# A change to a kernel

A Trainium2 kernel in raw Bass. Each change is traced through the code before it is run; then its result is given, and at the end why.

## The inputs

From the reference program:

~~~python
kernel_name = 'mk_gnn_resnorm_d1_gnn_r32_1c1727'
_drawn_inputs = setup_inputs
def setup_inputs(seed: int=0):
    np.random.seed(seed)
    _w = jnp.asarray
    def _rec_inputs():
        import jax
        import jax.numpy as jnp
        _gk = jax.random.key(seed)
        x = -0.001812 + 1 * jax.random.normal(jax.random.fold_in(_gk, 1), (3125, 32), jnp.float32)
        _s = jax.random.randint(jax.random.fold_in(_gk, 2), (25000,), 0, 3125, jnp.int32)
        _d = jax.random.randint(jax.random.fold_in(_gk, 3), (25000,), 0, 3125, jnp.int32)
        _loop = jnp.arange(3125, dtype=jnp.int32)
        src = jnp.concatenate([_s, _d, _loop])
        dst = jnp.concatenate([_d, _s, _loop])
        _o = jnp.argsort(dst, stable=True)
        src = src[_o]
        dst = dst[_o]
        edge_attr_10 = jax.random.uniform(jax.random.fold_in(_gk, 12), (53125, 10), jnp.float32, 0.0, 0.999998)
        edge_attr_3 = 0.00158508 + 0.999651 * jax.random.normal(jax.random.fold_in(_gk, 13), (53125, 3), jnp.float32)
        edge_weight = jax.random.uniform(jax.random.fold_in(_gk, 14), (53125,), jnp.float32, 0.0, 0.999997)
        return (x, src, dst, edge_attr_10, edge_attr_3, edge_weight)
    x, src, dst, edge_attr_10, edge_attr_3, edge_weight = _rec_inputs()
    def _L0_gnn_setup():
        import jax, jax.numpy as jnp
        import numpy as np
        SQRT3 = 3.0 ** 0.5
        def _mlp(emb, w1, w2):
            h = jax.nn.relu(emb @ w1 / jnp.sqrt(jnp.float32(w1.shape[0])))
            return h @ w2 / jnp.sqrt(jnp.float32(w2.shape[0]))
        key = jax.random.key(seed)
        ks = jax.random.split(key, 10)
        N, E = (10000, 5000)
        x = jax.random.normal(ks[0], (N, 32), jnp.float32)
        edge_src = jax.random.randint(ks[1], (E,), 0, N)
        edge_dst = jax.random.randint(ks[2], (E,), 0, N)
        edge_vec = jax.random.normal(ks[3], (E, 3), jnp.float32)
        emb = jax.random.uniform(ks[4], (E, 10), jnp.float32)
        norm = jax.random.uniform(ks[5], (E,), jnp.float32)
        fc1_w1 = jax.random.normal(ks[6], (10, 16), jnp.float32)
        fc1_w2 = jax.random.normal(ks[7], (16, 512), jnp.float32)
        fc2_w1 = jax.random.normal(ks[8], (10, 16), jnp.float32)
        fc2_w2 = jax.random.normal(ks[9], (16, 384), jnp.float32)
        return dict(x=x, edge_src=edge_src, edge_dst=edge_dst, edge_vec=edge_vec, emb=emb, norm=norm, num_nodes=N, fc1_w1=fc1_w1, fc1_w2=fc1_w2, fc2_w1=fc2_w1, fc2_w2=fc2_w2)
    _L0_gnn_all = _L0_gnn_setup()
    _L0_gnn_in = {k: v for k, v in _L0_gnn_all.items() if k in ('fc1_w1', 'fc1_w2', 'fc2_w1', 'fc2_w2')}
    del _L0_gnn_all
    return {'x': x, 'src': src, 'dst': dst, 'edge_attr_10': edge_attr_10, 'edge_attr_3': edge_attr_3, 'edge_weight': edge_weight, 'L0_gnn_fc1_w1': _L0_gnn_in['fc1_w1'], 'L0_gnn_fc1_w2': _L0_gnn_in['fc1_w2'], 'L0_gnn_fc2_w1': _L0_gnn_in['fc2_w1'], 'L0_gnn_fc2_w2': _L0_gnn_in['fc2_w2']}
def setup_inputs(seed=0):
    import zlib
    import numpy as np
    out = dict(_drawn_inputs(seed))
    spreads = {}
    factors = {}
    for name, (base, spread) in spreads.items():
        noise = np.random.default_rng([zlib.crc32(name.encode()), seed]).standard_normal(out[name].shape)
        drawn = base * np.exp(spread * noise) if base else spread * noise
        out[name] = jnp.asarray(drawn.astype(out[name].dtype))
    for name, factor in factors.items():
        out[name] = (out[name] * factor).astype(out[name].dtype)
    return out
~~~

## The kernel

This version passes the check below. Parts that the changes do not touch are left out, as marked.

~~~python
import math
from contextlib import ExitStack
import concourse.bass as bass
from concourse import mybir
F32 = mybir.dt.float32
BF16 = mybir.dt.bfloat16
I32 = mybir.dt.int32
ALU = mybir.AluOpType
ACT = mybir.ActivationFunctionType
AX = mybir.AxisListType
N = 3125
E = 53125
D = 32
TE = 128
T = 4
BE = TE * T
NB = -(-E // BE)
EP = NB * BE
TILES = NB * T
WIN = 42
PARTS = 3
OH = 10
P = 125
NT = N // P
OC = 40
HID = 10
SB = 12
# ... lines 28 to 38 stand in the diff
            return ctx.enter_context(nc.sbuf_tensor(name, shape, dt))
# ... lines 40 to 53 stand in the diff
        of_group = sb("of_group", [128, 4])
        of_part = sb("of_part", [128, 4])
        sum_m = sb("sum_m", [128, 4, 8])
        rep_m = sb("rep_m", [128, 4, 16, 8], BF16)
        less = [sb(f"less{n}", [128, 128], BF16) for n in range(2)]
        w_first = sb("w_first", [96, 2, 128], BF16)
# ... lines 60 to 82 stand in the diff
        e_part = sb("e_part", [SB * HID, PARTS, BE], BF16)
        fe_r = [sb(f"fe{n}", [128, T, 4, 32]) for n in range(2)]
        along_r = [sb(f"along{n}", [128, T, 3, 16]) for n in range(2)]
        f_r = [sb(f"f{n}", [128, BE]) for n in range(2)]
# ... lines 87 to 90 left out
        u_r = [sb(f"u{n}", [128, BE]) for n in range(2)]
        v_s = sb("v_s", [128, BE], BF16)
        m1 = sb("m1", [128, T, 4, 16])
        m2 = sb("m2", [128, T, 2, 16])
# ... lines 95 to 101 stand in the diff
        at = [20 * T * OC]
        def early(rows, size):
            first = at[0]
            at[0] += size
            assert at[0] <= NB * T * OC
# ... lines 107 to 120 stand in the diff
        xd = sb("xd", [128, T, D])
        dst_w = sb("dst_w", [128, T])
        eo_s = z_s[:, 0, 0:T * D].rearrange("p (t d) -> p t d", t=T)
        oh_w = z_s[:, 1:3, :].rearrange("p a e -> p (a e)")[:, 0:T * P].rearrange("p (t m) -> p t m", t=T)
# ... lines 125 to 129 left out
        ps = ctx.enter_context(nc.psum_tensor("ps", [128, 8, 512], F32))
        f_ps = ps[:, 4, :]
        s2_ps = ps[:, 5, :]
        h1_ps = ps[:, 5, :]
        rows_ps = ps[:, 4, 0:T * D].rearrange("p (t d) -> p t d", t=T)
# ... lines 135 to 147 stand in the diff
        nodes_loaded = sem("nodes_loaded")
        pool_consts = sem("pool_consts")
        zeroed = sem("zeroed")
        acc_zeroed = sem("acc_zeroed")
# ... lines 152 to 154 left out
        misfit_parts = sem("misfit_parts")
        misfit_sum = sem("misfit_sum")
# ... lines 157 to 161 left out
        x_part_ready = sem("x_part_ready")
        x_rest_ready = sem("x_rest_ready")
        x_stored = sem("x_stored")
        weights_ready = sem("weights_ready")
        place_ready = sem("place_ready")
# ... lines 167 to 172 left out
        e_loaded = sem("e_loaded")
        e_part_ready = sem("e_part_ready")
# ... lines 175 to 182 stand in the diff
        fe_copied = sem("fe_copied")
        directed = sem("directed")
        along_done = sem("along_done")
        f_turned = sem("f_turned")
        f_copied = sem("f_copied")
# ... lines 188 to 198 left out
        u_ready = sem("u_ready")
# ... lines 200 to 207 left out
        ohs_ready = sem("ohs_ready")
        node_done = sem("node_done")
# ... lines 210 to 224 left out
        def real(m):
            return 0 <= m < NB
        STEPS = range(-5, NB + 1)
        @block.sync
        def _(sp):
            def load_window(m):
# ... lines 231 to 238 stand in the diff
                    sp.wait_ge(h2_done, m - 2)
                for first in (0, 32, 64):
                    sp.dma_start(emb_r[m % 3][first:first + PARTS * HID], e_dram[:, m * HID:m * HID + HID, :]
                                 ).then_inc(emb_loaded[m % 3], 16)
            def load_super(q):
                rows = min(SB, NB - SB * q) * HID
                if q >= 1:
                    sp.wait_ge(e_part_ready, PARTS * q)
                sp.dma_start(e_in[0:rows], emb[SB * HID * q:SB * HID * q + rows, :]).then_inc(e_loaded, 16)
            def store_super(q):
                rows = min(SB, NB - SB * q) * HID
                sp.wait_ge(e_part_ready, PARTS * (q + 1))
                sp.dma_start(e_dram[:, SB * HID * q:SB * HID * q + rows, :].rearrange("n r e -> r n e"), e_part[0:rows]
                             ).then_inc(e_stored, 16)
            sp.dma_start(src_i[:, 0:TA], src_t[:, 0:TA]).then_inc(src_loaded, 16)
            sp.dma_start(xt_s, xp.rearrange("(p m) c -> p m c", p=P)).then_inc(xt_loaded, 16)
            load_super(0)
            sp.dma_start(bases[:], bases_row).then_inc(bases_loaded, 16)
            sp.dma_start(w1_s, w1).then_inc(weights_loaded, 16)
# ... lines 258 to 269 stand in the diff
            load_window(2)
            load_emb(1)
            load_window(3)
# ... lines 273 to 278 stand in the diff
                    sp.dma_start(xt_n[:], xt).then_inc(nodes_loaded, 16)
# ... lines 280 to 283 left out
                if i >= 6 and i % SB == 6 and i // SB + 1 < SUPERS:
# ... lines 285 to 290 stand in the diff
            sp.wait_ge(stored, 32)
        @block.gpsimd
        def _(pool):
            def gather(m, first, end):
# ... lines 295 to 328 left out
            def directions(m):
# ... lines 330 to 332 left out
                pool.wait_ge(rows_copied, m + 1)
# ... lines 334 to 338 left out
                nc.gpsimd.tensor_tensor(along_r[m % 2][:], fe[:, :, 1:4, 0:16], r, ALU.mult)
                nc.gpsimd.tensor_tensor(fe[:, :, 1:4, 16:32], fe[:, :, 0:1, 0:16].to_broadcast([128, T, 3, 16]), r,
                                        ALU.mult).then_inc(directed, 1)
            nc.gpsimd.memset(no_rows[:], 0.0).then_inc(zeroed, 1)
# ... lines 343 to 352 stand in the diff
            gather(0, 0, 2)
# ... lines 354 to 398 left out
        def _(act):
            def tanhs(k):
# ... lines 401 to 410 stand in the diff
                    act.wait_ge(g_done, m - 1)
                nc.scalar.copy(f_r[m % 2][:], f_ps).then_inc(f_copied, 1)
            def copy_u(k):
# ... lines 414 to 416 left out
                nc.scalar.copy(u_r[k % 2][:], s2_ps).then_inc(u_ready, 1)
# ... lines 418 to 423 left out
            def copy_rows(m):
                act.wait_ge(rows_done, m + 1)
                if m >= 2:
# ... lines 427 to 437 stand in the diff
            def hidden_1(m):
# ... lines 439 to 441 left out
                nc.scalar.activation(h1_r[m % 2][:], h1_ps, ACT.Relu, scale=1.0 / math.sqrt(10.0)).then_inc(h1_ready, 1)
            def hidden_2(m):
# ... lines 444 to 446 left out
                nc.scalar.activation(h2_r[m % 3][:], h2_ps, ACT.Relu, scale=1.0 / math.sqrt(10.0)).then_inc(h2_ready, 1)
            def part_of_emb(q, n):
# ... lines 449 to 455 left out
                nc.scalar.copy(e_part[0:rows, n, :], (e_in if n == 0 else e_rest)[0:rows]).then_inc(e_part_ready, 1)
            def later_emb(i):
                if i >= 3 and i % SB == 3 and i // SB + 1 < SUPERS:
# ... lines 459 to 467 stand in the diff
            nc.scalar.activation(nrm_t[:, 0:TA], n2_t[:, 0:TA], ACT.Sqrt).then_inc(norm_ready, 1)
            for n in range(PARTS):
                if n == 0:
# ... lines 471 to 477 stand in the diff
            act.dma_start(e_dram[:, 0:SB * HID, :].rearrange("n r e -> r n e"), e_part[0:SB * HID]).then_inc(e_stored, 16)
# ... lines 479 to 481 left out
            for first in (0, 32, 64):
                act.dma_start(emb_r[0][first:first + PARTS * HID], e_dram[:, 0:HID, :]).then_inc(emb_loaded[0], 16)
            for i in STEPS:
# ... lines 485 to 494 left out
                if real(i + 3):
# ... lines 496 to 501 stand in the diff
                    part_of_v(i, 2)
                if real(i - 3):
                    tanhs(i - 3)
                if real(i - 1):
# ... lines 506 to 522 stand in the diff
                nc.scalar.activation(sq[:, first:end, :], yn[:, first:end, :], ACT.Square).then_inc(squared, 1)
            act.wait_ge(var_ready, 1)
            nc.scalar.activation(st[:, 2, :], st[:, 1, :], ACT.Sqrt).then_inc(std_ready, 1)
            first, end = HALVES[1]
            act.wait_ge(y_ready, 2)
            act.dma_start(out.rearrange("(p m) d -> p m d", p=P)[:, first:end, :], yn[0:P, first:end, :]).then_inc(stored, 16)
        @block.vector
        def _(dve):
            setup = [0]
            def link(ins):
# ... lines 533 to 545 stand in the diff
                    dve.wait_ge(vect_loaded, 16 if first == 0 else 32)
                    return nc.vector.tensor_tensor(r4[:, part, 1:4], vt[:, part], vt[:, part], ALU.mult)
                if step == 1:
                    return nc.vector.tensor_reduce(n2_t[:, part], r4[:, part, 1:4], AX.X, ALU.add)
                if step == 2:
                    dve.wait_ge(norm_ready, 1 if first == 0 else 2)
# ... lines 552 to 560 left out
                return nc.vector.tensor_tensor(r4[:, part, 1:4], vt[:, part],
                                               inv_t[:, part].unsqueeze(2).to_broadcast([128, end - first, 3]), ALU.mult)
            nc.vector.memset(warm[:], 1.0).then_inc(warm_set, 1)
# ... lines 564 to 593 stand in the diff
            dve.wait_ge(misfit_sum, 1)
            nc.vector.tensor_copy(misfits[:], ps[0:1, 7, 0:1]).then_inc(misfits_ready, 1)
            link(nc.vector.tensor_tensor(w1_s, w1_s, w_first[:], ALU.subtract))
            link(nc.vector.tensor_copy(w1_mid, w1_s))
            nc.vector.tensor_copy(w_first[32:64], w1_mid[32:64]).then_inc(weights_ready, 1)
            nc.vector.tensor_tensor(w_first[64:96], w1_s[64:96], w1_mid[64:96], ALU.subtract).then_inc(weights_ready, 1)
# ... lines 600 to 606 stand in the diff
            link(nc.vector.tensor_reduce(of_group[:], ident[:].rearrange("p (g c) -> p g c", g=4), AX.X, ALU.add))
            link(nc.vector.tensor_reduce(of_part[:], ident[:].rearrange("p (g n c) -> p n g c", g=4, n=4), AX.XY, ALU.add))
            nc.vector.tensor_scalar(less[1][:], ident[:], of_part[:, 2:3], -1.0, ALU.mult, ALU.mult).then_inc(rep_step, 1)
# ... lines 610 to 612 left out
            nc.vector.tensor_scalar(less[0][:], ident[:], of_part[:, 1:2], -1.0, ALU.mult, ALU.mult).then_inc(rep_step, 1)
            for g in range(4):
                link(nc.vector.tensor_scalar(sel_g[:, g, :], sel_w[:], of_group[:, g:g + 1], of_part[:, 0:1], ALU.mult, ALU.mult))
                nc.vector.tensor_copy(rep_m[:, g], sel_g[:, g, :].unsqueeze(1).to_broadcast([128, 16, 8])).then_inc(rep_step, 1)
            def late_constants():
# ... lines 618 to 623 stand in the diff
                dve.wait_ge(g_done, m + 1)
                dve.wait_ge(h1_ready, m + 1)
                nc.vector.tensor_tensor(p_s[:], ps[:, 0:4, :], h1_r[m % 2][:].unsqueeze(1).to_broadcast([128, 4, BE]),
                                        ALU.mult).then_inc(p_done, 1)
# ... lines 628 to 631 left out
            def accumulate(k, base):
                dve.wait_ge(node_done, k + 1)
                if k == 0:
                    dve.wait_ge(acc_zeroed, 1)
# ... lines 636 to 677 left out
            for i in STEPS:
# ... lines 679 to 684 left out
                if real(i - 5):
                    base = base_of(i - 5)
# ... lines 687 to 692 left out
                if real(i - 4):
# ... lines 694 to 701 stand in the diff
                    if i == at_step:
# ... lines 703 to 717 left out
            base = base_of(a)
# ... lines 719 to 722 left out
            base = base_of(b)
# ... lines 724 to 727 left out
            for k in (c, d):
                base = base_of(k)
# ... lines 730 to 735 stand in the diff
                    nc.vector.tensor_copy(dst_w[:], dst_f[:, bass.ds(i * T, T)]).then_inc(fb_step, 1)
                    nc.vector.tensor_copy(eo_s, eo_all[:, bass.ds(i, 1), :, 8:OC].rearrange("p b t d -> p (b t) d")
                                          ).then_inc(fb_step, 1)
                    dve.wait_ge(fb_step, i * (2 + 2 * NT) + 3)
                    dve.sem_inc(fb_turn, 1)
                    with dve.Fori(0, NT) as m:
                        nc.vector.tensor_tensor(oh_w, iota[:].unsqueeze(1).to_broadcast([128, T, P]),
                                                dst_w[:].unsqueeze(2).to_broadcast([128, T, P]), ALU.is_equal).then_inc(fb_oh, 1)
                        dve.wait_ge(fb_oh, i * NT + m + 1)
                        nc.vector.tensor_scalar(dst_w[:], dst_w[:], -float(P), None, ALU.add).then_inc(fb_step, 1)
                        dve.wait_ge(fb_mm, i * NT + m + 1)
# ... lines 747 to 771 left out
            nc.vector.tensor_scalar(st[:, 1, :], st[:, 5, :], 1.0 / D, EPS, ALU.mult, ALU.add).then_inc(var_ready, 1)
# ... lines 773 to 778 left out
            for first, end in HALVES:
                nc.vector.tensor_tensor(yn[:, first:end, :], yn[:, first:end, :],
                                        st[:, 3, first:end].unsqueeze(2).to_broadcast([128, end - first, D]),
# ... lines 782 to 801 stand in the diff
                last.then_inc(f_turned, 1)
            def sum_1(m):
# ... lines 804 to 809 left out
                for g in range(4):
                    last = nc.tensor.matmul(v_ps[32 * g:32 * g + 32], sum_m[:].rearrange("p n c -> p (n c)"), p_s[:, g, :],
                                            start=True, stop=True)
                last.then_inc(s1_step, 1)
# ... lines 814 to 816 left out
            def sum_2(k):
                pe.wait_ge(z_done, k + 1)
                if k == 0:
                    pe.wait_ge(weights_ready, 4)
                    pe.wait_ge(consts_ready, 3)
                pe.wait_ge(h1_ready, min(k + 3, NB))
                for g in range(4):
                    last = nc.tensor.matmul(s2_ps[32 * g:32 * g + 32], w_z[:, min(g, 1), :], z_s[:, g, :],
                                            start=True, stop=True)
                last.then_inc(s2_done, 1)
# ... lines 827 to 837 stand in the diff
                pe.wait_ge(p_done, min(k + 2, NB))
                pe.wait_ge(v_step, 3 * k + 3)
                for g in range(4):
                    last = nc.tensor.matmul(ps[:, g, :], rep_m[32 * g:32 * g + 32, g].rearrange("p j c -> p (j c)"), v_s[32 * g:32 * g + 32],
                                            start=True, stop=True)
                last.then_inc(rep_done, 1)
            def rows(m):
                pe.wait_ge(window_loaded[m % 3], 16 * (m // 3 + 1))
                pe.wait_ge(oht_copied, m + 1)
                if m == 1:
                    pe.wait_ge(rows_copied, 1)
# ... lines 849 to 857 stand in the diff
                bank = 0 if k == NB - 1 else 7
# ... lines 859 to 862 left out
                for t in range(T):
                    last = nc.tensor.transpose(ps[:, bank, TE * t:TE * t + TE], u_r[k % 2][:, TE * t:TE * t + TE], ident[:])
                last.then_inc(tr_done, 1)
# ... lines 866 to 875 left out
            def first_layer(m):
                pe.wait_ge(f_copied, m + 1)
                if m >= 2:
                    pe.wait_ge(z_done, m - 1)
                for g in range(4):
                    last = nc.tensor.matmul(ps[:, g, :], w_f[32 * g:32 * g + 32], f_r[m % 2][32 * g:32 * g + 32],
                                            start=True, stop=True)
                last.then_inc(g_done, 1)
# ... lines 884 to 890 stand in the diff
            def nodes_themselves():
                pe.wait_ge(nodes_loaded, 16)
                for h in range(2):
                    for g in range(4):
                        nc.tensor.matmul(ps[32 * g:32 * g + 32, 2 + h, 0:CHUNK // 2], centre[32 * g:32 * g + 32],
# ... lines 896 to 902 stand in the diff
                    hidden_2(i)
                if real(i):
# ... lines 905 to 910 stand in the diff
                    misfits_of_all()
# ... lines 912 to 918 left out
                    less_part(i, 0)
# ... lines 920 to 926 stand in the diff
                    sum_2(i - 1)
# ... lines 928 to 941 left out
            with pe.If(flag):
                with pe.Fori(0, NB) as i:
                    with pe.Fori(0, NT) as m:
                        pe.wait_ge(fb_oh, i * NT + m + 1)
                        for t in range(T):
                            last = nc.tensor.matmul(ps[0:D, 0, 0:P], eo_s[:, t, :], oh_w[:, t, :],
# ... lines 948 to 952 left out
            for h in range(2):
                for g in range(4):
                    first = g * CHUNK + h * CHUNK // 2
                    last = nc.tensor.matmul(ps[32 * g:32 * g + 32, 2 + h, 0:CHUNK // 2], centre[:],
                                            acc[:, first:first + CHUNK // 2], start=False, stop=True)
            last.then_inc(nodes_summed, 1)
def kernel(x, src, dst, edge_attr_10, edge_attr_3, edge_weight,
# ... lines 960 to 974 left out
    xp = np.concatenate([s, v[:, :, 0], v[:, :, 1], v[:, :, 2]], axis=1)
    src_p, dst_p = padded(src, 0), padded(dst, dst[-1])
    vec_p, wgt_p = padded(edge_attr_3, 1.0), padded(edge_weight, 0.0)
    base = dst_p[::BE]
    w1 = np.zeros((3, 32, 2, 128), w11.dtype)
    w1[:, 0:PARTS * HID, 0] = np.tile(np.repeat(w11, 8, axis=1), (PARTS, 1))
    w1[:, 0:PARTS * HID, 1] = np.tile(np.repeat(w21, 8, axis=1), (PARTS, 1))
    kinds = w12.reshape(16, 4, 16, 8).transpose(1, 2, 0, 3).reshape(4, 16, 128)
    w2a = np.zeros((4, 2, 16, 2, 128), w12.dtype)
# ... lines 984 to 987 left out
    w2b = np.zeros((128, 2, 4, 8), w22.dtype)
    for n, kind in enumerate((2, 0, 4)):
        w2b[:, 0, n], w2b[:, 1, n] = second[kind], second[kind + 1]
# ... lines 991 to 997 stand in the diff
    for name, a in given.items():
        a = np.ascontiguousarray(a)
# ... lines 1000 to 1005 left out
~~~

## The check

Each version is built for the chip and then run in the instruction-level simulator with its race detector on. The run must end, and the outputs must be finite and agree with the reference within bounds. A version can fail by a data race, a semaphore race, a deadlock, NaN or inf, wrong values, a read of memory that it has not written, or a refusal by the build. The simulator fills memory that was never written with NaN and refuses most reads of bytes that still belong to an earlier tile.

## Change 1, to the kernel above

~~~diff
--- before.py
+++ after.py
@@ -28,11 +28,13 @@
 SUPERS = -(-NB // SB)
 CHUNK = 32 * NT
 CA = 16
+CB = 4
+KP = 5
 TA = CA * T
 HALVES = ((0, 13), (13, NT))
 SQRT3 = math.sqrt(3.0)
 EPS = 1e-5
-def program(nc, xp, xt, src_t, dst_t, base_t, bases_row, emb, vec_t, wgt, w1, w2a, w2b, out):
+def program(nc, xp, xt, src_t, dst_t, dst_rows, base_col, bases_row, emb, vec_t, wgt, w1, w2a, w2b, out):
     ctx = ExitStack()
     with ctx:
         def sb(name, shape, dt=F32):
@@ -40,14 +42,17 @@
         def sem(name):
             return ctx.enter_context(nc.semaphore(name))
         ident = sb("ident", [128, 128])
-        ident_h = sb("ident_h", [128, 128], BF16)
         ones = sb("ones", [128, 1])
         warm = sb("warm", [128, 1])
         warmed = sb("warmed", [128, 1])
         iota_i = sb("iota_i", [128, P], I32)
         iota = sb("iota", [128, P])
-        rank_i = sb("rank_i", [128, WIN], I32)
-        rank = sb("rank", [128, WIN], BF16)
+        rank_i = sb("rank_i", [KP, WIN, PARTS], I32)
+        rank = sb("rank", [KP, WIN, PARTS])
+        rank_c = sb("rank_c", [KP, WIN, PARTS])
+        rank_high = sb("rank_high", [KP, WIN, PARTS], BF16)
+        spread_s = sb("spread_s", [KP, WIN, PARTS])
+        spread = sb("spread", [KP, WIN, PARTS], BF16)
         strip_sum = sb("strip_sum", [128, D])
         sel_w = sb("sel_w", [128, 8])
         sel_g = sb("sel_g", [128, 4, 8])
@@ -60,23 +65,24 @@
         w_f = sb("w_f", [128, 128])
         w_z = sb("w_z", [128, 2, D])
         no_rows = sb("no_rows", [WIN, PARTS, D], BF16)
+        place_r = [sb(f"place{n}", [KP, CB * BE], BF16) for n in range(3)]
         src_i = sb("src_i", [128, TILES], I32)
         dst_i = sb("dst_i", [128, TILES], I32)
         dst_f = sb("dst_f", [128, TILES])
-        base_i = sb("base_i", [128, NB], I32)
-        base_f = sb("base_f", [128, NB])
+        base_i = sb("base_i", [NB, 1], I32)
+        base_f = sb("base_f", [NB, 1])
         bases = sb("bases", [1, NB], I32)
-        place = sb("place", [128, TILES], BF16)
         wgt_s = sb("wgt_s", [128, TILES])
         r4 = sb("r4", [128, TILES, 4])
         ext = sb("ext", [128, 1])
         misfits = sb("misfits", [1, 1], I32)
         e_dram = nc.dram_tensor("e_dram", (PARTS, NB * HID, BE), BF16, kind="Internal").ap()
-        x_dram = nc.dram_tensor("x_dram", (PARTS, N + WIN, D), BF16, kind="Internal").ap()
+        x_dram = nc.dram_tensor("x_dram", (N + WIN, PARTS, D), BF16, kind="Internal").ap()
+        place_dram = nc.dram_tensor("place_dram", (KP, NB * BE), BF16, kind="Internal").ap()
         xs_r = [sb(f"xs{n}", [128, T, D]) for n in range(4)]
-        window_r = [sb(f"window{n}", [WIN, PARTS, D], BF16) for n in range(3)]
-        oh_r = [sb(f"oh{n}", [128, T, WIN], BF16) for n in range(OH)]
-        oht_r = [sb(f"oht{n}", [WIN, BE], BF16) for n in range(2)]
+        window_r = [sb(f"window{n}", [WIN * PARTS, D], BF16) for n in range(3)]
+        ohs_r = [sb(f"ohs{n}", [128, T, WIN]) for n in range(OH)]
+        oht_r = [sb(f"oht{n}", [WIN * PARTS, BE], BF16) for n in range(2)]
         emb_r = [sb(f"emb{n}", [96, BE], BF16) for n in range(3)]
         e_in = sb("e_in", [SB * HID, BE])
         e_rest = sb("e_rest", [SB * HID, BE])
@@ -95,7 +101,6 @@
         gsc = sb("gsc", [128, T, 16])
         m4 = sb("m4", [128, T, 3, 8])
         m5_r = [sb(f"m5_{n}", [128, T, 3, 8]) for n in range(2)]
-        ohs_r = [sb(f"ohs{n}", [128, T, WIN]) for n in range(2)]
         acc = sb("acc", [128, 4 * CHUNK])
         eo_all = sb("eo_all", [128, NB, T, OC])
         late = eo_all[:].rearrange("p b t c -> p (b t c)")
@@ -107,14 +112,17 @@
             return late[0:rows, first:first + size]
         xt_s = early(P, NT * D).rearrange("p (m c) -> p m c", m=NT)
         x_rest = early(P, NT * D).rearrange("p (m c) -> p m c", m=NT)
-        x_part = early(P, PARTS * NT * D // 2).bitcast(BF16).rearrange("p (n m c) -> p n m c", n=PARTS, m=NT)
+        x_part = early(P, PARTS * NT * D // 2).bitcast(BF16).rearrange("p (m n c) -> p m n c", n=PARTS, m=NT)
         vt = early(128, 3 * TILES).rearrange("p (e k) -> p e k", k=3)
         n2_t = early(128, TILES)
         nrm_t = early(128, TILES)
         inv_t = early(128, TILES)
         tmp_t = early(128, TILES)
-        place_f = early(128, TILES)
-        bad = early(128, TILES)
+        dst_row_i = early(NB, BE).bitcast(I32)
+        place_f = early(NB, BE)
+        place_sq = early(NB, BE)
+        bad = early(NB, BE)
+        place_part = early(NB, KP * BE // 2).bitcast(BF16).rearrange("p (n e) -> p n e", n=KP)
         w1_s = early(96, 2 * 128).rearrange("p (n c) -> p n c", n=2)
         w1_mid = early(96, 128).bitcast(BF16).rearrange("p (n c) -> p n c", n=2)
         w2a_s = early(128, 2 * 128).rearrange("p (n c) -> p n c", n=2)
@@ -135,13 +143,19 @@
         h2_ps = ps[:, 6, :]
         v_ps = ps[:, 7, :]
         node_ps = ps[:, 6, 0:WIN]
-        oht_ps = ps[0:WIN, 6, :].bitcast(BF16)[:, 0:BE]
+        oht_ps = ps[0:WIN * PARTS, 6, :]
+        ohs_ps = ps[:, 4, T * D:T * D + T * WIN].rearrange("p (t m) -> p t m", t=T)
         turned_ps = ps[:, 7, :]
         last_ps = ps[:, 0, :]
         src_loaded = sem("src_loaded")
         xt_loaded = sem("xt_loaded")
         vect_loaded = sem("vect_loaded")
         dst_loaded = sem("dst_loaded")
+        dst_rows_loaded = sem("dst_rows_loaded")
+        place_loaded = [sem(f"place_loaded{n}") for n in range(3)]
+        place_stored = sem("place_stored")
+        place_step = sem("place_step")
+        spread_ready = sem("spread_ready")
         bases_loaded = sem("bases_loaded")
         weights_loaded = sem("weights_loaded")
         wgt_loaded = sem("wgt_loaded")
@@ -175,8 +189,8 @@
         e_rest_ready = sem("e_rest_ready")
         e_stored = sem("e_stored")
         emb_zeroed = sem("emb_zeroed")
-        oh_made = sem("oh_made")
-        oht_turned = sem("oht_turned")
+        oht_spread = sem("oht_spread")
+        ohs_spread = sem("ohs_spread")
         oht_copied = sem("oht_copied")
         rows_done = sem("rows_done")
         rows_copied = sem("rows_copied")
@@ -231,8 +245,13 @@
                 if m >= 3:
                     sp.wait_ge(rows_done, m - 2)
                 base = sp.value_load(bases[0:1, m:m + 1], min_val=0, max_val=N - 1)
-                sp.dma_start(window_r[m % 3][:], x_dram[:, bass.ds(base, WIN), :].rearrange("n m c -> m n c")
+                sp.dma_start(window_r[m % 3][:], x_dram[bass.ds(base, WIN), :, :].rearrange("m n c -> (m n) c")
                              ).then_inc(window_loaded[m % 3], 16)
+            def load_places(q):
+                if q >= 3:
+                    sp.wait_ge(ohs_spread, CB * (q - 2))
+                    sp.wait_ge(oht_spread, CB * (q - 2))
+                sp.dma_start(place_r[q % 3][:], place_dram[:, q * CB * BE:(q + 1) * CB * BE]).then_inc(place_loaded[q % 3], 16)
             def load_emb(m):
                 sp.wait_ge(e_stored, 16 * (m // SB + 1))
                 if m >= 3:
@@ -258,12 +277,15 @@
             sp.dma_start(w2a_s, w2a).then_inc(weights_loaded, 16)
             sp.dma_start(w_z[:].rearrange("p n c -> p (n c)"), w2b).then_inc(weights_loaded, 16)
             sp.wait_ge(zeroed, 1)
-            sp.dma_start(x_dram[:, N:N + WIN, :].rearrange("n m c -> m n c"), no_rows[:]).then_inc(x_stored, 16)
-            for n in range(PARTS):
-                sp.wait_ge(x_part_ready, n + 1)
-                sp.dma_start(x_dram[n, 0:N, :].rearrange("(p m) c -> p m c", p=P), x_part[:, n, :, :]).then_inc(x_stored, 16)
+            sp.dma_start(x_dram[N:N + WIN, :, :], no_rows[:]).then_inc(x_stored, 16)
+            sp.wait_ge(place_step, 5)
+            sp.dma_start(place_dram.rearrange("n (b e) -> b n e", b=NB), place_part).then_inc(place_stored, 16)
+            sp.wait_ge(place_stored, 16)
+            load_places(0)
+            sp.wait_ge(x_part_ready, PARTS)
+            sp.dma_start(x_dram[0:N, :, :].rearrange("(p m) n c -> p m n c", p=P), x_part).then_inc(x_stored, 16)
             sp.wait_ge(bases_loaded, 16)
-            sp.wait_ge(x_stored, 64)
+            sp.wait_ge(x_stored, 32)
             load_window(0)
             load_window(1)
             sp.wait_ge(emb_zeroed, 3)
@@ -273,6 +295,8 @@
             sp.dma_start(vt[:, TA:TILES, :], vec_t[:, TA:TILES, :]).then_inc(vect_loaded, 16)
             sp.dma_start(src_i[:, TA:TILES], src_t[:, TA:TILES]).then_inc(src_loaded, 16)
             load_emb(2)
+            load_places(1)
+            load_places(2)
             sp.dma_start(wgt_s[:], wgt).then_inc(wgt_loaded, 16)
             for i in STEPS:
                 if i == 3:
@@ -285,6 +309,8 @@
                     store_super(i // SB + 1)
                 if real(i + 3) and i + 3 >= 3:
                     load_emb(i + 3)
+                if i >= 0 and i % CB == 0 and CB * (i // CB + 3) < NB:
+                    load_places(i // CB + 3)
             sp.wait_ge(y_ready, 1)
             first, end = HALVES[0]
             sp.dma_start(out.rearrange("(p m) d -> p m d", p=P)[:, first:end, :], yn[0:P, first:end, :]).then_inc(stored, 16)
@@ -343,10 +369,11 @@
             nc.gpsimd.memset(ones[:], 1.0).then_inc(pool_consts, 1)
             nc.gpsimd.memset(ident[:], 0.0).then_inc(pool_consts, 1)
             nc.gpsimd.iota(iota_i[:], pattern=[[1, P]], base=0, channel_multiplier=0).then_inc(pool_consts, 1)
-            nc.gpsimd.iota(rank_i[:], pattern=[[1, WIN]], base=0, channel_multiplier=0).then_inc(pool_consts, 1)
+            nc.gpsimd.iota(rank_i[:], pattern=[[1, WIN], [0, PARTS]], base=0, channel_multiplier=0).then_inc(pool_consts, 1)
             pool.wait_ge(pool_consts, 4)
             nc.gpsimd.affine_select(out=ident[:], in_=ident[:], compare_op=ALU.not_equal, fill=1.0, base=0,
                                     pattern=[[-1, 128]], channel_multiplier=1).then_inc(pool_consts, 1)
+            nc.gpsimd.memset(place_part[:, 3:KP, :], 1.0).then_inc(place_step, 1)
             for n in range(3):
                 nc.gpsimd.memset(emb_r[n][:], 0.0).then_inc(emb_zeroed, 1)
             pool.wait_ge(src_loaded, 16)
@@ -401,10 +428,10 @@
                 act.wait_ge(gsc_done, k + 1)
                 nc.scalar.activation(eo_all[:, k, :, 0:16], gsc[:], ACT.Tanh).then_inc(tanh_done, 1)
             def copy_oht(m):
-                act.wait_ge(oht_turned, m + 1)
+                act.wait_ge(oht_spread, m + 1)
                 if m >= 2:
                     act.wait_ge(rows_done, m - 1)
-                nc.scalar.copy(oht_r[m % 2][:], oht_ps).then_inc(oht_copied, 1)
+                nc.scalar.activation(oht_r[m % 2][:], oht_ps, ACT.Relu).then_inc(oht_copied, 1)
             def copy_f(m):
                 act.wait_ge(f_turned, m + 1)
                 if m >= 2:
@@ -427,11 +454,13 @@
                     act.wait_ge(f_turned, m - 1)
                 nc.scalar.copy(fe_r[m % 2][:, :, :, 8:16], rows_ps.rearrange("p t (g u) -> p t g u", u=8)
                                ).then_inc(rows_copied, 1)
-            def copy_one_hot(k):
-                act.wait_ge(oh_made, k + 1)
-                if k >= 2:
-                    act.wait_ge(node_done, k - 1)
-                nc.scalar.copy(ohs_r[k % 2][:], oh_r[k % OH][:]).then_inc(ohs_ready, 1)
+            def copy_one_hot(m):
+                act.wait_ge(ohs_spread, m + 1)
+                if m >= 1:
+                    act.wait_ge(rows_done, m)
+                if m >= OH:
+                    act.wait_ge(node_done, m - OH + 1)
+                nc.scalar.activation(ohs_r[m % OH][:], ohs_ps, ACT.Relu).then_inc(ohs_ready, 1)
             def part_of_v(m, n):
                 act.wait_ge(s1_step, 3 * m + n + 1)
                 nc.scalar.copy(v_s[:], v_ps).then_inc(v_step, 1)
@@ -459,9 +488,10 @@
                     part_of_emb(i // SB + 1, 0)
                 if i >= 4 and i % SB == 4 and i // SB + 1 < SUPERS:
                     part_of_emb(i // SB + 1, 1)
+            act.dma_start(dst_row_i, dst_rows).then_inc(dst_rows_loaded, 16)
+            act.dma_start(base_i[:], base_col).then_inc(dst_rows_loaded, 16)
             act.dma_start(vt[:, 0:TA, :], vec_t[:, 0:TA, :]).then_inc(vect_loaded, 16)
             act.dma_start(dst_i[:], dst_t).then_inc(dst_loaded, 16)
-            act.dma_start(base_i[:], base_t).then_inc(dst_loaded, 16)
             act.wait_ge(warm_set, 1)
             nc.scalar.activation(warmed[:], warm[:], ACT.Sqrt)
             act.wait_ge(n2_ready, 1)
@@ -471,7 +501,7 @@
                     act.wait_ge(xt_loaded, 16)
                 else:
                     act.wait_ge(x_rest_ready, n)
-                nc.scalar.copy(x_part[:, n, :, :], xt_s if n == 0 else x_rest).then_inc(x_part_ready, 1)
+                nc.scalar.copy(x_part[:, :, n, :], xt_s if n == 0 else x_rest).then_inc(x_part_ready, 1)
                 if n < 2:
                     part_of_emb(0, n)
             act.wait_ge(e_part_ready, PARTS)
@@ -496,6 +526,8 @@
                     copy_rows(i + 3)
                 if real(i + 3) and i >= 2:
                     copy_sources(i + 3)
+                if real(i + 4):
+                    copy_one_hot(i + 4)
                 if real(i + 4) and i + 4 >= 1:
                     copy_oht(i + 4)
                 if real(i):
@@ -506,17 +538,12 @@
                     copy_u(i - 1)
                 if real(i + 2):
                     copy_f(i + 2)
-                if real(i - 4):
-                    copy_one_hot(i - 4)
                 later_emb(i)
                 if i == 2:
                     act.wait_ge(n2_ready, 2)
                     nc.scalar.activation(nrm_t[:, TA:TILES], n2_t[:, TA:TILES], ACT.Sqrt).then_inc(norm_ready, 1)
-            copy_one_hot(NB - 3)
             tanhs(NB - 2)
-            copy_one_hot(NB - 2)
             tanhs(NB - 1)
-            copy_one_hot(NB - 1)
             nc.scalar.activation(warmed[:], warm[:], ACT.Sqrt)
             for n, (first, end) in enumerate(HALVES):
                 act.wait_ge(nodes_turned, n + 1)
@@ -533,13 +560,9 @@
                 setup[0] += 1
                 ins.then_inc(setup_step, 1)
                 dve.wait_ge(setup_step, setup[0])
-            def one_hot(m):
-                nc.vector.tensor_tensor(oh_r[m % OH][:], rank[:].unsqueeze(1).to_broadcast([128, T, WIN]),
-                                        place[:, T * m:T * m + T].unsqueeze(2).to_broadcast([128, T, WIN]),
-                                        ALU.is_equal).then_inc(oh_made, 1)
             def rest_of_x(n):
                 dve.wait_ge(x_part_ready, n + 1)
-                nc.vector.tensor_tensor(x_rest, xt_s if n == 0 else x_rest, x_part[:, n, :, :], ALU.subtract).then_inc(x_rest_ready, 1)
+                nc.vector.tensor_tensor(x_rest, xt_s if n == 0 else x_rest, x_part[:, :, n, :], ALU.subtract).then_inc(x_rest_ready, 1)
             def directions(step, first, end):
                 part = slice(first, end)
                 if step == 0:
@@ -564,30 +587,40 @@
             nc.vector.memset(r4[:, :, 0:1], 1.0).then_inc(setup_step, 1)
             setup[0] += 1
             dve.wait_ge(pool_consts, 5)
-            link(nc.vector.tensor_copy(ident_h[:], ident[:]))
             link(nc.vector.tensor_copy(rank[:], rank_i[:]))
-            nc.vector.memset(acc[:], 0.0).then_inc(acc_zeroed, 1)
+            link(nc.vector.tensor_tensor(rank_c[:], rank[:], rank[:], ALU.mult))
+            link(nc.vector.tensor_scalar(rank_c[:], rank_c[:], -1.0, 1.0, ALU.mult, ALU.add))
+            link(nc.vector.tensor_copy(rank_high[:], rank_c[:]))
+            link(nc.vector.tensor_tensor(rank_c[:], rank_c[:], rank_high[:], ALU.subtract))
+            link(nc.vector.tensor_scalar(spread_s[:], rank[:], ident[0:KP, 0:1], 2.0, ALU.mult, ALU.mult))
+            for row in (1, 2):
+                link(nc.vector.tensor_scalar(spread_s[:], spread_s[:], ident[0:KP, row:row + 1], None, ALU.subtract))
+            link(nc.vector.scalar_tensor_tensor(out=spread_s[:], in0=rank_high[:], scalar=ident[0:KP, 3:4], in1=spread_s[:],
+                                                op0=ALU.mult, op1=ALU.add))
+            link(nc.vector.scalar_tensor_tensor(out=spread_s[:], in0=rank_c[:], scalar=ident[0:KP, 4:5], in1=spread_s[:],
+                                                op0=ALU.mult, op1=ALU.add))
+            nc.vector.tensor_copy(spread[:], spread_s[:]).then_inc(spread_ready, 1)
+            dve.wait_ge(dst_rows_loaded, 32)
+            link(nc.vector.tensor_copy(place_f, dst_row_i))
+            link(nc.vector.tensor_copy(base_f[:], base_i[:]))
+            link(nc.vector.tensor_scalar(place_f, place_f, base_f[:], None, ALU.subtract))
+            nc.vector.tensor_copy(place_part[:, 0, :], place_f).then_inc(place_step, 1)
+            link(nc.vector.tensor_tensor(place_sq, place_f, place_f, ALU.mult))
+            nc.vector.tensor_copy(place_part[:, 1, :], place_sq).then_inc(place_step, 1)
+            dve.wait_ge(place_step, 3)
+            nc.vector.tensor_tensor(place_part[:, 2, :], place_sq, place_part[:, 1, :], ALU.subtract).then_inc(place_step, 1)
             link(directions(0, 0, TA))
             directions(1, 0, TA).then_inc(n2_ready, 1)
             for step in range(2, 7):
                 link(directions(step, 0, TA))
             directions(7, 0, TA).then_inc(r4_ready, 1)
             rest_of_x(0)
-            dve.wait_ge(dst_loaded, 32)
-            link(nc.vector.tensor_copy(dst_f[:], dst_i[:]))
-            link(nc.vector.tensor_copy(base_f[:], base_i[:]))
             dve.wait_ge(x_rest_ready, 1)
             rest_of_x(1)
-            link(nc.vector.tensor_tensor(place_f.rearrange("p (b t) -> p b t", t=T), dst_f[:].rearrange("p (b t) -> p b t", t=T),
-                                         base_f[:].unsqueeze(2).to_broadcast([128, NB, T]), ALU.subtract))
-            nc.vector.tensor_copy(place[:], place_f).then_inc(place_ready, 1)
-            dve.wait_ge(place_ready, 1)
-            one_hot(0)
-            one_hot(1)
-            one_hot(2)
+            nc.vector.memset(acc[:], 0.0).then_inc(acc_zeroed, 1)
             link(nc.vector.tensor_scalar(bad, place_f, float(WIN), None, ALU.is_ge))
             link(nc.vector.scalar_tensor_tensor(out=bad, in0=place_f, scalar=0.0, in1=bad, op0=ALU.is_lt, op1=ALU.add))
-            nc.vector.tensor_reduce(ext[:], bad, AX.X, ALU.add).then_inc(misfit_parts, 1)
+            nc.vector.tensor_reduce(ext[0:NB], bad, AX.X, ALU.add).then_inc(misfit_parts, 1)
             c1, c2 = 0.25 / math.sqrt(32.0), 1.0 / 16.0
             dve.wait_ge(weights_loaded, 48)
             link(nc.vector.tensor_copy(w_first[:], w1_s))
@@ -600,7 +633,6 @@
             link(nc.vector.tensor_scalar(w_f[:], w2a_s[:, 1, :], c1 * SQRT3, None, ALU.mult))
             nc.vector.scalar_tensor_tensor(out=w_f[:], in0=w2a_s[:, 0, :], scalar=c1, in1=w_f[:], op0=ALU.mult,
                                            op1=ALU.add).then_inc(weights_ready, 1)
-            one_hot(3)
             link(nc.vector.tensor_reduce(sel_w[:], ident[:].rearrange("p (j c) -> p c j", j=16), AX.X, ALU.add))
             link(nc.vector.memset(sum_m[:, 3:4, :], 0.0))
             nc.vector.tensor_copy(sum_m[:, 0:3, :], sel_w[:].unsqueeze(1).to_broadcast([128, 3, 8])).then_inc(consts_ready, 1)
@@ -618,6 +650,8 @@
                 link(nc.vector.tensor_scalar(w_z[:], w_z[:], c2, None, ALU.mult))
                 nc.vector.tensor_scalar(w_z[:, 0, 16:24], w_z[:, 0, 16:24], SQRT3, None, ALU.mult).then_inc(weights_ready, 1)
                 nc.vector.tensor_copy(iota[:], iota_i[:]).then_inc(consts_ready, 1)
+                dve.wait_ge(dst_loaded, 16)
+                nc.vector.tensor_copy(dst_f[:], dst_i[:]).then_inc(place_ready, 1)
                 link(nc.vector.tensor_reduce(strip_sum[:], ident[:].rearrange("p (g c) -> p c g", g=4), AX.X, ALU.add))
                 nc.vector.tensor_scalar(centre[:], strip_sum[:], -1.0 / D, None, ALU.add).then_inc(consts_ready, 1)
             def products(m):
@@ -694,8 +728,6 @@
                     outputs(i - 4)
                 if real(i + 2):
                     sum_along(i + 2)
-                if real(i + 5) and i + 5 >= 4:
-                    one_hot(i + 5)
                 if i == 0:
                     late_constants()
                 for step, at_step in enumerate((0, 1, 3, 4, 5, 6, 7, 8)):
@@ -730,6 +762,7 @@
                 accumulate(k, base)
             with dve.If(flag):
                 dve.wait_ge(acc_done, NB)
+                dve.wait_ge(place_ready, 1)
                 nc.vector.memset(acc[:], 0.0).then_inc(fb_step, 1)
                 dve.wait_ge(fb_step, 1)
                 with dve.Fori(0, NB) as i:
@@ -782,20 +815,38 @@
                                         ALU.mult).then_inc(y_ready, 1)
         @block.tensor
         def _(pe):
-            def turn_one_hot(m):
-                pe.wait_ge(oh_made, m + 1)
+            def spread_places(m):
+                pe.wait_ge(place_loaded[(m // CB) % 3], 16 * (m // (3 * CB) + 1))
+                if m == 0:
+                    pe.wait_ge(spread_ready, 1)
                 if m >= 1:
                     pe.wait_ge(oht_copied, m)
                 if m >= 4:
                     pe.wait_ge(h2_ready, m - 3)
                 if m >= 9:
                     pe.wait_ge(acc_done, m - 8)
+                first = m % CB * BE
+                nc.tensor.matmul(oht_ps, spread[:].rearrange("p m n -> p (m n)"), place_r[(m // CB) % 3][:, first:first + BE],
+                                 start=True, stop=True).then_inc(oht_spread, 1)
+            def spread_edges(m):
+                pe.wait_ge(place_loaded[(m // CB) % 3], 16 * (m // (3 * CB) + 1))
+                if m == 0:
+                    pe.wait_ge(spread_ready, 1)
+                if m >= 1:
+                    pe.wait_ge(ohs_ready, m)
+                if m >= 2:
+                    pe.wait_ge(rows_copied, m - 1)
+                if m >= 3:
+                    pe.wait_ge(f_copied, m - 2)
+                first = m % CB * BE
                 for t in range(T):
-                    last = nc.tensor.transpose(oht_ps[:, TE * t:TE * t + TE], oh_r[m % OH][:, t, :], ident_h[:])
-                last.then_inc(oht_turned, 1)
+                    last = nc.tensor.matmul(ohs_ps[:, t, :], place_r[(m // CB) % 3][:, first + TE * t:first + TE * t + TE],
+                                            spread[:, :, 0], start=True, stop=True)
+                last.then_inc(ohs_spread, 1)
             def turn_features(m):
                 pe.wait_ge(along_done, m + 1)
                 pe.wait_ge(rows_copied, min(m + 2, NB))
+                pe.wait_ge(ohs_ready, min(m + 3, NB))
                 for t in range(T):
                     last = nc.tensor.transpose(f_ps[:, TE * t:TE * t + TE],
                                                fe_r[m % 2][:, t].rearrange("p g c -> p (g c)"), ident[:])
@@ -827,11 +878,10 @@
             def over_nodes(k):
                 pe.wait_ge(eo_done, k + 1)
                 if k + 6 > NB:
-                    pe.wait_ge(ohs_ready, k + 1)
                     pe.wait_ge(acc_done, k)
                 pe.wait_ge(h2_ready, min(k + 6, NB))
                 for t in range(T):
-                    last = nc.tensor.matmul(node_ps[32 * t:32 * t + 32], eo_all[:, k, t, 8:OC], ohs_r[k % 2][:, t, :],
+                    last = nc.tensor.matmul(node_ps[32 * t:32 * t + 32], eo_all[:, k, t, 8:OC], ohs_r[k % OH][:, t, :],
                                             start=True, stop=True)
                 last.then_inc(node_done, 1)
             def repeat(k):
@@ -849,9 +899,8 @@
                 if m >= 2:
                     pe.wait_ge(f_copied, m - 1)
                 for t in range(T):
-                    for n in range(PARTS):
-                        last = nc.tensor.matmul(rows_ps[:, t, :], oht_r[m % 2][:, TE * t:TE * t + TE],
-                                                window_r[m % 3][:, n, :], start=(n == 0), stop=(n == PARTS - 1))
+                    last = nc.tensor.matmul(rows_ps[:, t, :], oht_r[m % 2][:, TE * t:TE * t + TE], window_r[m % 3][:],
+                                            start=True, stop=True)
                 last.then_inc(rows_done, 1)
             def turn(k):
                 pe.wait_ge(u_ready, k + 1)
@@ -884,7 +933,7 @@
             def misfits_of_all():
                 pe.wait_ge(pool_consts, 5)
                 pe.wait_ge(misfit_parts, 1)
-                nc.tensor.matmul(ps[0:1, 7, 0:1], ext[:], ones[:], start=True, stop=True).then_inc(misfit_sum, 1)
+                nc.tensor.matmul(ps[0:1, 7, 0:1], ext[0:NB], ones[0:NB], start=True, stop=True).then_inc(misfit_sum, 1)
             def keep_warm(n):
                 for _ in range(n):
                     nc.tensor.matmul(ps[:, 1, 0:128], ident[:], ident[:], start=True, stop=True)
@@ -896,7 +945,7 @@
                                          xt_n[32 * g:32 * g + 32, h * CHUNK // 2:(h + 1) * CHUNK // 2], start=True, stop=False)
             for i in STEPS:
                 if i == -4:
-                    turn_one_hot(0)
+                    spread_places(0)
                 if real(i - 1):
                     repeat(i - 1)
                 if real(i):
@@ -905,6 +954,8 @@
                     sum_1(i)
                 if real(i - 5):
                     over_nodes(i - 5)
+                if real(i + 4):
+                    spread_edges(i + 4)
                 if real(i + 3):
                     rows(i + 3)
                 if i == -4:
@@ -920,7 +971,7 @@
                 if real(i + 1):
                     first_layer(i + 1)
                 if real(i + 4) and i + 4 >= 1:
-                    turn_one_hot(i + 4)
+                    spread_places(i + 4)
                 if real(i):
                     less_part(i, 1)
                 if real(i - 1):
@@ -991,7 +1042,7 @@
     xt = np.zeros((4 * CHUNK, D), x.dtype)
     xt[0:N] = x
     given = {"xp": xp, "xt": xt.reshape(4, CHUNK, D).swapaxes(1, 2).reshape(128, CHUNK), "src_t": by_tile(src_p), "dst_t": by_tile(dst_p),
-             "base_t": np.repeat(base[None], 128, axis=0), "bases_row": base[None],
+             "dst_rows": dst_p.reshape(NB, BE), "base_col": base[:, None], "bases_row": base[None],
              "emb": padded(edge_attr_10, 0.0).reshape(NB, BE, HID).swapaxes(1, 2).reshape(NB * HID, BE), "vec_t": by_tile(vec_p), "wgt": by_tile(wgt_p),
              "w1": w1.reshape(96, 2, 128), "w2a": w2a.reshape(128, 2, 128), "w2b": w2b.reshape(128, 64)}
     arrays, args = {}, {}
~~~

### Trace

**Step 1. The hunks in order.**
- Constants `CB = 4`, `KP = 5`. New inputs `dst_rows` and `base_col` replace `base_t`.
- `ident_h`, `place` and `oh_r` go. `rank*`, `spread_s`, `spread` [5, 42, 3] and `place_r` (3 slots, [5, 2048] bf16) come. `base_i`/`base_f` become [104, 1].
- `x_dram` becomes (N+42, 3, 32). `place_dram` is (5, 53248). `window_r` and `oht_r` have 126 partitions. `ohs_r` has 10 slots.
- Early area: `x_part` is reordered. `dst_row_i`, `place_f`, `place_sq`, `bad` and `place_part` sit on 104 rows.
- PSUM: `oht_ps` is bank 6 on 126 partitions. `ohs_ps` is bank 4, columns 128 to 296.
- Semaphores: `dst_rows_loaded`, `place_loaded[3]`, `place_stored`, `place_step`, `spread_ready`, `oht_spread`, `ohs_spread`.
- SP: stores of x and places, `load_places`, window access.
- Pool: `rank_i` pattern, memset of `place_part[:, 3:KP, :]`.
- ACT: `copy_oht` and `copy_one_hot` become Relu, with new loads and positions.
- DVE: builds `spread` and `place_part`; `one_hot` calls go; `dst_f` moves.
- PE: `spread_places`, `spread_edges`, new waits, single-matmul `rows`, and misfits on NB rows.

**Step 2. Sizes.** NB = ceil(53125/512) = 104, so 26 place groups. The early area starts at 3200 of 16640 elements. The printed pieces are 800 + 800 + 1200 + 1248 + 4·416 + 4·512 + 1280 + 256 + 128 + 256 = 9680, and 3200 + 9680 = 12880. 3760 elements of that area are left. The SBUF growth is mainly `place_r` (12288 bytes) and eight more `ohs_r` slots (5376), less `oh_r` (3360). The total cannot be formed.

**Step 3. Is the arithmetic right?** The product is 2rp − p² + (1 − r²) = 1 − (p − r)². `spread_s` starts as `rank * ident[:,0] * 2`, nonzero on partition 0 only. Subtracting `ident` columns 1 and 2 puts −1 on partitions 1 and 2. The two `scalar_tensor_tensor` calls put the high and low parts of 1 − r² on partitions 3 and 4. With r ≤ 41, 2r ≤ 82 and |1 − r²| ≤ 1680 in two bf16 parts are exact. Relu gives 1 on a match and 0 at any other integer distance. The values would be right.

**Step 4. Are the new matmuls legal?** `spread_places` takes [5, 126] and [5, 512] and writes 512 fp32 columns, exactly one bank. `spread_edges` takes [5, 128] and [5, 42] and ends at column 296. Row order m·3 + n of `spread` agrees with `"m n c -> (m n) c"` of the window, so one K = 126 product sums the three bf16 parts.

**Step 5. Bank 4: can ACT read while PE writes?** The Trainium skill's PSUM page requires guarding by bank, not address. Take i = 10: `spread_edges(14)` waits `ohs_ready` 14, `rows_copied` 13 and `f_copied` 12, which are the last three readers from step 9. Then `rows(13)` follows in PE order. ACT's `copy_one_hot(14)` waits `ohs_spread` 15 and `rows_done` 14, so it starts after `rows(13)`. `turn_features(12)` waits `rows_copied` 14 and `ohs_ready` 15. At i = 100 there is no `spread_edges(104)`; `rows(103)` waits `f_copied` 102, which follows `copy_one_hot(103)` on ACT. These orders hold.

**Step 6. Bank 6.** `spread_places(14)` waits `oht_copied` 14, `h2_ready` 11 and `acc_done` 6, which covers `over_nodes(5)` of the same step. The lines that guard the next `h2_ps` write are left out. 

**Step 7. Ring of `ohs_r`.** `copy_one_hot(14)` overwrites slot 4, last read by `over_nodes(4)`; `node_done >= 5` covers it. The removed `ohs_ready` wait of `over_nodes` is replaced by the `turn_features` waits, which run ahead on the same PE queue and reach NB at the end.

**Step 8. Ring of `place_r`.** Group 3 waits `ohs_spread` and `oht_spread` at 4, the counts after group 0. PE waits 32 for m = 12. The last group, 25, is loaded at i = 88. In the steady state this is consistent. `load_places(1)` stands behind `load_window(3)`, which needs `rows_done` 1; `rows(0)` needs only group 0, so there is no cycle there.

**Step 9. How does group 0 get into DRAM?** SP executes
`sp.wait_ge(place_step, 5)`
before the store of `place_part`. Which instructions increment `place_step`?
- Pool: `memset(place_part[:, 3:KP, :], 1.0).then_inc(place_step, 1)`, once, outside any loop. Value 1.
- DVE: `tensor_copy(place_part[:, 0, :], place_f)`. Value 2.
- DVE: `tensor_copy(place_part[:, 1, :], place_sq)`. Value 3.
- DVE: `dve.wait_ge(place_step, 3)`, which is satisfied, then the subtract into row 2. Value 4.

The `link` helper raises `setup_step`, not this semaphore. The semaphore is new in this change, so no omitted unchanged line can raise it, and every changed line is printed. The maximum is 4, against a wait for 5.

**Step 10. Could the value be larger?** One memset covers both ones rows, 3 and 4, and raises the count by 1. A count of 5 would suit one increment per row, but the code has four instructions. The increment argument is 1 everywhere. The suspicion stands.

**Step 11. Following the stall.** SP never passes the wait. `place_dram` is not stored, and `load_places(0)` is never issued. PE at i = −4 calls `spread_places(0)`, which waits `place_loaded[0]` at 16, and stays there. ACT's `copy_one_hot(0)` and `copy_oht(0)` have no producer. SP also never issues the main `x_dram` store, windows or output. No path goes around it.

**Step 12. Does anything fail sooner?** Before the stall, DVE waits `dst_rows_loaded` at 32, given by two ACT DMAs of 16. `base_f` and `place_f` are written before use, with `link` between dependent steps. `bad` is computed from `place_f`, and `ext[0:NB]` is written before its matmul. The `rank_i` iota precedes `pool_consts` 5. Two-input DVE operations start at partition 0. No earlier fault shows.

**Step 13. Weighing.** The arithmetic, the bank 4 order and both rings hold on the printed lines. The wait of SP for `place_step` 5, with only four increments in the whole program, should stop the kernel on every schedule. The forecast is a hang, met before the first edge block is processed.

Verdict before the run: it deadlocks (chance of passing: 3 in 100).

### Result

The version deadlocked.

~~~text
DeadlockException: Deadlock detected!
simulate(): machine quiescent with 18 timeline(s) still parked — deadlock:
  core 0 I-11490: parked on SemWait { wait: SyncWait { sync_type: semaphore, id: 122, ant_name: Some("misfit_sum"), wait_mode: sem_ge_imm, wait_value: Some(1), wait_reg: None }, receive_overhead_ns: 7 }
  core 0 I-15408: parked on SemWait { wait: SyncWait { sync_type: semaphore, id: 105, ant_name: Some("place_loaded0"), wait_mode: sem_ge_imm, wait_value: Some(16), wait_reg: None }, receive_overhead_ns: 12 }
  core 0 I-2294: parked on SemWait { wait: SyncWait { sync_type: semaphore, id: 123, ant_name: Some("misfits_ready"), wait_mode: sem_ge_imm, wait_value: Some(1), wait_reg: None }, receive_overhead_ns: 8 }
[cut]
~~~

## Trying a fix

Step 9 found this: I-15408, parked on `place_loaded0` for 16, is the starved load behind SP's wait for `place_step` 5, against four increments. I-11490 on `misfit_sum` likely follows; the message is cut before SP's own wait. The repair must wait for exactly those four.

~~~diff
--- before.py
+++ after.py
@@ -279,5 +279,5 @@
             sp.wait_ge(zeroed, 1)
             sp.dma_start(x_dram[N:N + WIN, :, :], no_rows[:]).then_inc(x_stored, 16)
-            sp.wait_ge(place_step, 5)
+            sp.wait_ge(place_step, 4)
             sp.dma_start(place_dram.rearrange("n (b e) -> b n e", b=NB), place_part).then_inc(place_stored, 16)
             sp.wait_ge(place_stored, 16)
~~~

A count of 4 needs the Pool memset and all three DVE writes, so the store still sees every row of `place_part` finished, and none of the writers depends on SP passing this wait. The remaining risk lies in what the stall hid: the new orders in banks 4 and 6, the rings, and left-out lines. The printed waits look consistent, so a pass is likely. Chance of passing: 88 in 100.

The patched version failed with a data race.

~~~text
PsumBankConflict: PSUM bank conflict (core 0): PE WRITE(ps) and the earlier Activation READ(ps) both use PSUM bank 5, partitions 0-31, and nothing orders them: the earlier instruction is Activation instruction #1276 and engine PE is only synchronized with Activation instructions through #1274. Two engines may not access one 2048-byte PSUM bank within the same 32-partition quadrant at the same time, reads included and whether or not their bytes overlap (here partitions 0-127 on Activation and 0-31 on PE): the bank is one single-ported RAM per partition and the hardware does not arbitrate. On trn2 the NEFF runs to completion and NRT reports TRAINIUM_NC_ERROR_TYPE_PSUM_COLLISION (NRT_EXEC_COMPLETED_WITH_ERR, code 1004), a colliding read can return corrupted data and a colliding Activation or DVE write is mostly dropped; measured for every pairing of a PE write, an Activation read or write and a DVE read or write in one block, clean across quadrants and across banks. Order the two with a semaphore wait, or put them on different banks. (neuron-cc's scheduler fences such pairs, in a pass c
~~~

### A second try, on top of the first

The first try cured its fault: the deadlock is gone, and a second fault that it hid now shows. Only `sum_2` is printed writing bank 5 by quadrants, so the PE write to partitions 0-31 is likely `sum_2(103)`; the Activation read #1276 is likely `copy_u(102)`. In the last step `repeat(103)` waits `v_step` 312, which `part_of_v(103, 2)` raises. ACT then runs `tanhs(100)` and `copy_u(102)`, two instructions later, as #1274 and #1276 are. Before the change `over_nodes(99)` waited `ohs_ready` 100, raised after `copy_u(102)`. The change dropped that wait; the moved copy raises its counts earlier. `h1_ready` stays capped at 104. A repair must put each `sum_2(k)` after `copy_u(k - 1)`; waiting `u_ready` k inside `sum_2` states it where the bank is written. The message is cut at its end.

~~~diff
--- before.py
+++ after.py
@@ -868,4 +868,6 @@
             def sum_2(k):
                 pe.wait_ge(z_done, k + 1)
+                if k >= 1:
+                    pe.wait_ge(u_ready, k)
                 if k == 0:
                     pe.wait_ge(weights_ready, 4)
~~~

`copy_u(k - 1)` raises `u_ready` to k in ACT's step k, one step before PE reaches `sum_2(k)`, and it needs only `sum_2(k - 1)` and earlier work, so the wait closes the pair without a cycle. The main risk is another order in the tail, in bank 0 or 7, that also leaned on the dropped `ohs_ready` wait through left-out lines. The printed waits show none, so a pass is more likely than not. Chance of passing: 82 in 100.

The patched version passed the check.

The run confirms the two patches together: every wait is met and no bank conflict remains; the patched version was not run on a chip. It cures both faults. The `u_ready` wait stands at every k from 1; the tail is where the printed lines show it missing, and before that it likely repeats an order from left-out lines, such as those of the first hidden layer. That part is a guess, and no part of the change is given up.

## Why change 1 failed

The first rule comes from the code: a `wait_ge` passes only if the increments can reach its value. The memset of `place_part[:, 3:KP, :]` fills two rows but raises `place_step` once, so four increments stand for five rows. Four is reached only when all four writes have completed, so the store still follows every row.

The second rule is the one the Trainium skill's PSUM page gives: order two engines' accesses by bank and quadrant, whichever bytes they touch. `copy_u` reads bank 5 and `sum_2` writes it. In the tail the old `ohs_ready` wait in `over_nodes` carried that order as a side effect of where ACT made the copy.

A chip would hang on the first fault: the Trainium skill's page on debugging hangs names unsatisfiable semaphore waits as a cause, and nothing raises the count to 5. With only that wait mended, nothing printed keeps the bank 5 pair apart in the tail, and a collision there would be possible.

The trace in hindsight. The forecast of a hang was right, and step 9 decided it. Step 11's stall at `place_loaded[0]` is confirmed by the message.

Step 12's "Two-input DVE operations start at partition 0" holds for the printed ones before the stall but not for the whole program: behind the DVE wait for `misfit_sum`, the printed subtract of `w1_s[64:96]` and `w1_mid[64:96]` starts at 64, both inputs in one quadrant.

Step 7 weighed the removed `ohs_ready` wait only for `ohs_r`, where it holds. That wait also ordered bank 5 before `sum_2(103)`, and the `turn_features` waits do not give that order. The run of the first try showed the gap, so step 13's list of banks and rings was too short: bank 5 was missing from it. The first try's "The printed waits look consistent" was wrong for the same pair of accesses.

Steps 2 and 6 left unprinted lines open, and the stalled run did not reach the steady-state orders of steps 5 to 8. The patched version keeps those lines and passed, so the allocations fit and those orders held in that run.

To carry over. When a change adds a semaphore fed by several engines, list every instruction that raises it, counting its increment value once for each time it executes rather than once per row filled, and compare the highest reachable value with each wait. When a change removes a wait or moves its producer, list everything that stood before the old increment, and check each shared PSUM bank through the last steps, where other waits are capped or absent.
